# A change to a kernel

A Trainium2 kernel in Tile. Each change is traced through the code before it is run; then its result is given, and at the end why.

## The inputs

From the reference program:

~~~python
kernel_name = 'mk_xattn_ffn_d2_seqx_r8_3b5448'
~~~

The reference program's inputs, by name, type and shape:

~~~text
x: float32 [4, 256, 512]
ctx_4096: float32 [4, 1601, 512]
L0_xattn_Wq_d: float32 [512, 64]
L0_xattn_W_qk: float32 [64, 512]
L0_xattn_Wkv_d: float32 [512, 32]
L0_xattn_Wv_u: float32 [32, 512]
L0_ffn_weight_q: int32 [512, 512]
L0_ffn_scale: float32 [512, 4]
L0_ffn_zero_point: float32 [512, 4]
L0_ffn_bias: float32 [512]
L1_xattn_Wq: float32 [1536, 512]
L1_xattn_Wk: float32 [384, 512]
L1_xattn_Wv: float32 [384, 512]
L1_xattn_Wo: float32 [512, 1536]
L1_ffn_W: float32 [512, 512]
L1_ffn_b: float32 [512]
L1_ffn_A: float32 [512, 32]
L1_ffn_Bmat: float32 [32, 512]
L1_ffn_LiMEs: float32 [8, 32]
~~~

## The kernel

This version passes the check below. Lines that stand in the diff are not repeated here, as marked.

~~~python
import math
from contextlib import ExitStack
import concourse.bass as bass
import concourse.tile as tile
from concourse import bass_isa, mybir
from concourse._compat import with_exitstack
from concourse.masks import make_identity
F32 = mybir.dt.float32
I32 = mybir.dt.int32
AF = mybir.ActivationFunctionType
ALU = mybir.AluOpType
AX = mybir.AxisListType
P = 128
B, T, D = 4, 256, 512
S = 1601
NQ = T // P
NC = D // P
NT = B * NQ
LN_EPS = 1e-5
H0, L0 = 16, 32
LQ = 64
H1, KV, HD = 16, 4, 96
G = H1 // KV
S1 = T + S
R, E = 32, 8
LORA_SCALE = 16.0 / R
GATE_EPS = 1e-6
def splits(n, size):
    return [(a, min(size, n - a)) for a in range(0, n, size)]
@with_exitstack
def xattn_ffn_x2_kernel(
    ctx: ExitStack,
    tc: tile.TileContext,
    x: bass.AP,
    ctxT: bass.AP,
    wq_d: bass.AP,
    w_qk: bass.AP,
    wkv_d: bass.AP,
    wv_u: bass.AP,
    w0qT: bass.AP,
    scaleT: bass.AP,
    zeroT: bass.AP,
    b0: bass.AP,
    wqT: bass.AP,
    wkT: bass.AP,
    wvT: bass.AP,
    woT: bass.AP,
    w1T: bass.AP,
    b1: bass.AP,
    a_lo: bass.AP,
    b_lo: bass.AP,
    limes: bass.AP,
    limesT: bass.AP,
    out: bass.AP,
):
    nc = tc.nc
    const = ctx.enter_context(tc.tile_pool(name="const", bufs=1))
    big = ctx.enter_context(tc.tile_pool(name="big", bufs=1))
    work = ctx.enter_context(tc.tile_pool(name="work", bufs=2))
    small = ctx.enter_context(tc.tile_pool(name="small", bufs=4))
    psum = ctx.enter_context(
# ... lines 62 to 86 stand in the diff
        for c in range(NC):
            nc.sync.dma_start(out=t[:, c, :], in_=ctxT[b, c * P : (c + 1) * P, :])
        return t
    load_x(0)
    wq_d_sb = const.tile([P, NC, LQ], F32, name="wq_d_sb")
    nc.sync.dma_start(out=wq_d_sb, in_=wq_d.rearrange("(c p) n -> p c n", p=P))
    w_qk_sb = const.tile([LQ, H0, 4, L0], F32, name="w_qk_sb")
    for r in range(4):
        nc.sync.dma_start(
            out=w_qk_sb[:, :, r, :], in_=w_qk.rearrange("q (h l) -> q h l", l=L0)
        )
# ... lines 98 to 124 stand in the diff
        t = const.tile([P, k, n], F32, name=name)
# ... lines 126 to 135 stand in the diff
    nc.sync.dma_start(out=b_rows[0:R, :], in_=b_lo)
    nc.sync.dma_start(out=b_rows[R : R + 1, :], in_=b1)
    limesT_sb = const.tile([R, E], F32, name="limesT_sb")
    nc.sync.dma_start(out=limesT_sb, in_=limesT)
    limes_bd = const.tile([B * E, B, R], F32, name="limes_bd")
    nc.gpsimd.memset(limes_bd, 0.0)
    for b in range(B):
        nc.sync.dma_start(out=limes_bd[b * E : (b + 1) * E, b, :], in_=limes)
    zT = const.tile([R + 1, B * T], F32, name="zT")
# ... lines 145 to 151 stand in the diff
            nc.vector.bn_stats(st, xs[b * NQ + q])
            nc.vector.bn_aggr(mv[:, q, :], st)
        rstd = small.tile([P, NQ], F32, tag="rstd", name=f"rstd_{name}")
        nc.vector.tensor_scalar(rstd, mv[:, :, 1], LN_EPS, None, ALU.add)
        nc.gpsimd.tensor_tensor(rstd, rstd, neg_half, ALU.pow)
        for q in range(NQ):
            xn = ptile(f"xn_{name}_{q}")
            nc.vector.tensor_scalar(
                xn,
                xs[b * NQ + q],
                mv[:, q, 0:1],
                rstd[:, q : q + 1],
                ALU.subtract,
                ALU.mult,
            )
            tp = aux_psum(f"xn_tp_{name}_{q}")
            for c in range(NC):
                nc.tensor.transpose(
                    tp[:, c * P : (c + 1) * P], xn[:, c * P : (c + 1) * P], ident
                )
            nc.any.tensor_copy(
                xnT[:, :, q * P : (q + 1) * P],
# ... lines 174 to 240 stand in the diff
            nc.tensor.matmul(
                ps[:LQ, :T],
                lhsT=wq_d_sb[:, c, :],
                rhs=xnT[:, c, :],
                start=(c == 0),
                stop=(c == NC - 1),
# ... lines 247 to 277 stand in the diff
                ps = aux_psum(f"q0_ps_{b}_{hg}_{i}")
                for j in range(2):
                    h = hg * 4 + i * 2 + j
                    nc.tensor.matmul(
                        ps[:, j * T : (j + 1) * T],
                        lhsT=w_qk_sb[:, h, :, :].rearrange("q r l -> q (r l)"),
                        rhs=cqT,
# ... lines 285 to 323 stand in the diff
                    ps,
# ... lines 325 to 425 stand in the diff
    def l1_ffn(b):
        xnT = layernorm_T(b, f"f1_{b}")
        ps = aux_psum(f"z_ps_{b}")
        for c in range(NC):
            nc.tensor.matmul(
                ps[:R, :T],
                lhsT=a_sb[:, c, :],
                rhs=xnT[:, c, :],
                start=(c == 0),
                stop=(c == NC - 1),
            )
        nc.any.tensor_copy(zT[:R, b * T : (b + 1) * T], ps[:R, :T])
        ps = aux_psum(f"g_ps_{b}")
        for c in range(NC):
            nc.tensor.matmul(
                ps[:, :E],
                lhsT=xnT[:, c, 1:T:2],
                rhs=w1T_sb[:, c, :E],
                start=(c == 0),
                stop=False,
            )
        nc.tensor.matmul(
            ps[:, :E],
            lhsT=ones[R : R + 1, :],
            rhs=b_rows[R : R + 1, :E],
            start=False,
            stop=True,
        )
        nc.vector.tensor_copy(gate[:, 0, b, :], ps[:, :E])
        ps = aux_psum(f"d_ps_{b}")
        nc.tensor.matmul(
            ps[:, :E],
            lhsT=zT[:R, b * T + 1 : (b + 1) * T : 2],
            rhs=limesT_sb,
            start=True,
            stop=True,
        )
        nc.vector.tensor_copy(gate[:, 1, b, :], ps[:, :E])
        for q in range(NQ):
            ps = aux_psum(f"f1_ps_{b}_{q}")
            for c in range(NC):
                nc.tensor.matmul(
                    ps,
                    lhsT=xnT[:, c, q * P : (q + 1) * P],
                    rhs=w1T_sb[:, c, :],
                    start=(c == 0),
                    stop=(c == NC - 1),
                )
            xt = xs[b * NQ + q]
            nc.vector.tensor_tensor(xt, xt, ps, ALU.add)
    for b in range(B):
# ... lines 477 to 486 stand in the diff
    nc.gpsimd.partition_all_reduce(top, peak, P, bass_isa.ReduceOp.max)
    inv = small.tile([P, 2], F32, tag="inv", bufs=1, name="inv")
    nc.vector.tensor_scalar(inv, top, GATE_EPS, None, ALU.max)
    nc.vector.reciprocal(inv, inv)
    nc.vector.tensor_scalar(inv, inv, 0.5, None, ALU.mult)
    def gtile(name):
        return small.tile([P, B, E], F32, tag=name, bufs=1, name=name)
    def gcol(name):
        return small.tile([P, B], F32, tag=name, bufs=1, name=name)
    def wide(col):
        return col[:, :, None].to_broadcast([P, B, E])
    logits = gtile("logits")
    nc.vector.tensor_scalar(logits, gate[:, 0], inv[:, 0:1], None, ALU.mult)
    nc.vector.scalar_tensor_tensor(
        logits, gate[:, 1], inv[:, 1:2], logits, ALU.mult, ALU.add
    )
    lmax = gcol("lmax")
    nc.vector.tensor_reduce(lmax, logits, AX.X, ALU.max)
    nc.vector.tensor_tensor(logits, logits, wide(lmax), ALU.subtract)
    probs = gtile("probs")
    nc.scalar.activation(probs, logits, AF.Exp)
    psums = gcol("psums")
    nc.vector.tensor_reduce(psums, probs, AX.X, ALU.add)
    nc.vector.reciprocal(psums, psums)
    nc.vector.tensor_tensor(probs, probs, wide(psums), ALU.mult)
    ranked = gtile("ranked")
    for b in range(B):
        nc.vector.max(ranked[:, b, :], probs[:, b, :])
    sig = gtile("sig")
    nc.vector.tensor_tensor(
        sig, probs, ranked[:, :, 1:2].to_broadcast([P, B, E]), ALU.subtract
    )
    nc.scalar.activation(sig, sig, AF.Exp, scale=-2.0)
    nc.vector.tensor_scalar(sig, sig, 1.0, None, ALU.add)
    nc.vector.reciprocal(sig, sig)
    nc.vector.tensor_tensor(probs, probs, sig, ALU.mult)
    wsums = gcol("wsums")
    nc.vector.tensor_reduce(wsums, probs, AX.X, ALU.add)
    nc.vector.tensor_scalar(wsums, wsums, 1e-9, None, ALU.add)
    nc.vector.reciprocal(wsums, wsums)
    wts = ptile("wts")
    nc.gpsimd.memset(wts[:, :P], 0.0)
    nc.vector.tensor_tensor(
        wts[:, : B * E].rearrange("p (b e) -> p b e", b=B),
        probs,
        wide(wsums),
        ALU.mult,
# ... lines 534 to 540 stand in the diff
        nc.tensor.matmul(
            mix[:R, b * P : (b + 1) * P],
            lhsT=limes_bd[:, b, :],
            rhs=wtsT[: B * E, :P],
            start=True,
            stop=True,
        )
    pairs = zT[:R, :].rearrange("r (a s) -> r a s", s=2)
    nc.vector.scalar_tensor_tensor(
        pairs,
        pairs,
        LORA_SCALE,
        mix[:R, :, None].to_broadcast([R, B * P, 2]),
        ALU.mult,
        ALU.mult,
    )
    for t in range(NT):
        ps = aux_psum(f"out_ps_{t}")
        nc.tensor.matmul(
            ps,
            lhsT=zT[:, t * P : (t + 1) * P],
            rhs=b_rows[: R + 1, :],
# ... lines 563 to 570 stand in the diff
    import concourse.bacc as bacc
    from concourse.bass_utils import run_bass_kernel_spmd
    a = {k: np.asarray(v) for k, v in inputs.items()}
    ins = [
        ("x", a["x"].reshape(B * T, D)),
        ("ctxT", a["ctx_4096"].transpose(0, 2, 1)),
        ("wq_d", a["L0_xattn_Wq_d"]),
        ("w_qk", a["L0_xattn_W_qk"]),
        ("wkv_d", a["L0_xattn_Wkv_d"]),
        ("wv_u", a["L0_xattn_Wv_u"]),
        ("w0qT", a["L0_ffn_weight_q"].T),
        ("scaleT", a["L0_ffn_scale"].T),
        ("zeroT", a["L0_ffn_zero_point"].T),
        ("b0", a["L0_ffn_bias"].reshape(1, D)),
        ("wqT", a["L1_xattn_Wq"].T),
        ("wkT", a["L1_xattn_Wk"].T),
        ("wvT", a["L1_xattn_Wv"].T),
        ("woT", a["L1_xattn_Wo"].T),
        ("w1T", a["L1_ffn_W"].T),
        ("b1", a["L1_ffn_b"].reshape(1, D)),
        ("a_lo", a["L1_ffn_A"]),
        ("b_lo", a["L1_ffn_Bmat"]),
        ("limes", a["L1_ffn_LiMEs"]),
        ("limesT", a["L1_ffn_LiMEs"].T),
    ]
    nc = bacc.Bacc("TRN2", target_bir_lowering=False, num_devices=1)
    arrays, args = {}, []
    for name, v in ins:
        v = np.ascontiguousarray(v)
        arrays[f"in_{name}"] = v
        dt = mybir.dt.from_np(v.dtype)
        args.append(nc.dram_tensor(f"in_{name}", v.shape, dt, kind="ExternalInput").ap())
    args.append(nc.dram_tensor("out_0", (B * T, D), F32, kind="ExternalOutput").ap())
    with tile.TileContext(nc) as tc:
        xattn_ffn_x2_kernel(tc, *args)
    r = run_bass_kernel_spmd(nc, [arrays], core_ids=[0])
    return r.results[0]["out_0"].reshape(B, T, D)
~~~

## The check

Each version is built for the chip and then run in the instruction-level simulator with its race detector on. The run must end, and the outputs must be finite and agree with the reference within bounds. A version can fail by a data race, a semaphore race, a deadlock, NaN or inf, wrong values, a read of memory that it has not written, or a refusal by the build. The simulator fills memory that was never written with NaN and refuses most reads of bytes that still belong to an earlier tile. Tile gives a tile its slot at its first write; tiles of one tag take their slots in the order in which the code first writes them, while other ready work may be reordered; a deadlock over slots is found when the kernel is built.

## Change 1, to the kernel above

~~~diff
--- before.py
+++ after.py
@@ -62,25 +62,25 @@
         tc.tile_pool(name="psum", bufs=1, space=bass.MemoryType.PSUM)
     )
     def ptile(name):
-        return work.tile([P, 512], F32, tag="p", bufs=6, name=name)
-    def ttile(name):
-        return work.tile([P, 512], F32, tag="pt", bufs=5, name=name)
+        return work.tile([P, 512], F32, tag="p", bufs=2, name=name)
     def s_psum(name):
-        return psum.tile([P, 512], F32, tag="s", bufs=5, name=name)
+        return psum.tile([P, 4, T], F32, tag="s", bufs=2, name=name)
+    def o_psum(name):
+        return psum.tile([P, T], F32, tag="o", bufs=2, name=name)
     def aux_psum(name):
         return psum.tile([P, 512], F32, tag="aux", bufs=2, name=name)
-    def av_psum(name):
-        return psum.tile([P, 512], F32, tag="av", bufs=1, name=name)
     ident = const.tile([P, P], F32, name="ident")
     make_identity(nc, ident)
     ones = const.tile([P, P], F32, name="ones")
     nc.gpsimd.memset(ones, 1.0)
     neg_half = const.tile([P, NQ], F32, name="neg_half")
     nc.gpsimd.memset(neg_half, -0.5)
-    xs = [const.tile([P, D], F32, name=f"x_{t}") for t in range(NT)]
+    xs = {}
+    held = tc.dram_tile([NT * P, D], F32, name="held")
     def load_x(b):
         for q in range(NQ):
             t = b * NQ + q
+            xs[t] = work.tile([P, D], F32, tag="x", bufs=2 * NQ, name=f"x_{t}")
             nc.sync.dma_start(out=xs[t], in_=x[t * P : (t + 1) * P, :])
     def load_ctx(b):
         t = big.tile([P, NC, S], F32, tag="ctxT", name=f"ctxT_{b}")
@@ -98,27 +98,28 @@
     wkv_d_sb = const.tile([P, NC, L0], F32, name="wkv_d_sb")
     nc.sync.dma_start(out=wkv_d_sb, in_=wkv_d.rearrange("(c p) n -> p c n", p=P))
     first_ctx = load_ctx(0)
-    wv_bd = const.tile([P, 4, P], F32, name="wv_bd")
-    nc.gpsimd.memset(wv_bd, 0.0)
-    for j in range(4):
+    wv_h = const.tile([P, H0, 33], F32, name="wv_h")
+    nc.gpsimd.memset(wv_h, 0.0)
+    for r in (0, 64):
         nc.sync.dma_start(
-            out=wv_bd[j * L0 : (j + 1) * L0, :, j * 32 : (j + 1) * 32],
-            in_=wv_u.rearrange("l (g j d) -> l g j d", j=4, d=32)[:, :, j, :],
-        )
-    b_rows = const.tile([65, D], F32, name="b_rows")
-    nc.sync.dma_start(out=b_rows[64:65, :], in_=b0)
+            out=wv_h[r : r + L0, :, 0:32], in_=wv_u.rearrange("l (h d) -> l h d", d=32)
+        )
+        nc.gpsimd.memset(wv_h[r + 32 : r + 33, :, 32:33], 1.0)
+    b_rows = const.tile([R + 1, D], F32, name="b_rows")
+    b0_sb = const.tile([P, D], F32, name="b0_sb")
+    nc.sync.dma_start(out=b0_sb, in_=b0.to_broadcast([P, D]))
     w0T = const.tile([P, NC, D], F32, name="w0T")
     for c in range(NC):
-        raw = work.tile([P, 512], I32, tag="p", bufs=6, name=f"w0_raw_{c}")
+        raw = work.tile([P, 512], I32, tag="S", bufs=7, name=f"w0_raw_{c}")
         nc.sync.dma_start(out=raw, in_=w0qT[c * P : (c + 1) * P, :])
-        zb = ttile(f"w0_zero_{c}")
+        zb = ptile(f"w0_zero_{c}")
         nc.sync.dma_start(out=zb, in_=zeroT[c : c + 1, :].to_broadcast([P, D]))
-        sb = ttile(f"w0_scale_{c}")
+        sb = ptile(f"w0_scale_{c}")
         nc.sync.dma_start(out=sb, in_=scaleT[c : c + 1, :].to_broadcast([P, D]))
-        wf = ptile(f"w0_float_{c}")
+        wf = w0T[:, c, :]
         nc.vector.tensor_copy(wf, raw)
         nc.gpsimd.tensor_tensor(wf, wf, zb, ALU.subtract)
-        nc.gpsimd.tensor_tensor(w0T[:, c, :], wf, sb, ALU.mult)
+        nc.gpsimd.tensor_tensor(wf, wf, sb, ALU.mult)
     def load_weight(src, name):
         n = src.shape[1]
         k = src.shape[0] // P
@@ -126,10 +127,8 @@
         for c in range(k):
             nc.sync.dma_start(out=t[:, c, :], in_=src[c * P : (c + 1) * P, :])
         return t
+    wvT_sb = load_weight(wvT, "wvT_sb")
     wkT_sb = load_weight(wkT, "wkT_sb")
-    wqT_sb = load_weight(wqT, "wqT_sb")
-    wvT_sb = load_weight(wvT, "wvT_sb")
-    woT_sb = load_weight(woT, "woT_sb")
     w1T_sb = load_weight(w1T, "w1T_sb")
     a_sb = const.tile([P, NC, R], F32, name="a_sb")
     nc.sync.dma_start(out=a_sb, in_=a_lo.rearrange("(c p) r -> p c r", p=P))
@@ -145,7 +144,7 @@
     nc.gpsimd.memset(zT[R : R + 1, :], 1.0)
     gate = const.tile([P, 2, B, E], F32, name="gate")
     def layernorm_T(b, name):
-        xnT = work.tile([P, NC, T], F32, tag="xnT", bufs=1, name=f"xnT_{name}")
+        xnT = work.tile([P, NC, T], F32, tag="xnT", bufs=2, name=f"xnT_{name}")
         mv = small.tile([P, NQ, 2], F32, tag="mv", name=f"mv_{name}")
         for q in range(NQ):
             st = small.tile([P, 6], F32, tag="st", name=f"st_{name}_{q}")
@@ -174,67 +173,80 @@
                 tp.rearrange("p (c t) -> p c t", c=NC),
             )
         return xnT
-    def attend(name, nkeys, scores, values, width, av, slot, sums, head):
-        chunks = splits(nkeys, 512)
-        mx = small.tile([P, len(chunks)], F32, tag="mx", name=f"mx_{name}")
-        pss = []
-        for c, (k0, n) in enumerate(chunks):
-            ps = s_psum(f"s_{name}_{c}")
-            scores(ps, c, k0, n)
-            nc.vector.tensor_reduce(mx[:, c : c + 1], ps[:, :n], AX.X, ALU.max)
-            pss.append(ps)
-        nm = small.tile([P, 1], F32, tag="nm", name=f"nm_{name}")
-        nc.vector.tensor_reduce(nm, mx, AX.X, ALU.max, negate=True)
-        last = (nkeys - 1) // P
-        for c, (k0, n) in enumerate(chunks):
-            pe = ptile(f"p_{name}_{c}")
-            nc.scalar.activation(
-                pe[:, :n], pss[c][:, :n], AF.Exp, bias=nm, accum_out=sums[:, head, c : c + 1]
-            )
-            tp = aux_psum(f"tp_{name}_{c}")
-            pt = ttile(f"pt_{name}_{c}")
-            tiles = splits(n, P)
-            for i, (a, w) in enumerate(tiles):
-                nc.tensor.transpose(
-                    tp[:w, i * P : (i + 1) * P], pe[:, a : a + w], ident
-                )
-            full = n // P
-            if full:
-                nc.any.tensor_copy(pt[:, : full * P], tp[:, : full * P])
-            if n % P:
-                w = n % P
-                cols = slice(full * P, (full + 1) * P)
-                nc.any.tensor_copy(pt[:w, cols], tp[:w, cols])
-            for i, (a, w) in enumerate(tiles):
-                k = k0 // P + i
-                nc.tensor.matmul(
-                    av[:, slot * width : (slot + 1) * width],
-                    lhsT=pt[:w, i * P : (i + 1) * P],
-                    rhs=values(k, w),
-                    start=(k == 0),
-                    stop=(k == last),
-                )
-    def normalised(name, av, sums, nheads, width):
-        den = small.tile([P, nheads], F32, tag="den", name=f"den_{name}")
-        nc.vector.tensor_reduce(den, sums, AX.X, ALU.add)
-        nc.vector.reciprocal(den, den)
-        o = ptile(f"o_{name}")
-        n = nheads * width
-        nc.vector.tensor_tensor(
-            o[:, :n].rearrange("p (h d) -> p h d", h=nheads),
-            av[:, :n].rearrange("p (h d) -> p h d", h=nheads),
-            den[:, :, None].to_broadcast([P, nheads, width]),
-            ALU.mult,
-        )
-        tp = aux_psum(f"o_tp_{name}")
-        for i in range(n // P):
+    def softmax_T(name, groups, scores, scale):
+        tiles = []
+        mx = work.tile([P, 2, T], F32, tag="mx", bufs=2, name=f"mx_{name}")
+        for g, n in enumerate(groups):
+            ps = scores(g)
+            st = work.tile([P, 4, T], F32, tag="S", bufs=7, name=f"S_{name}_{g}")
+            nc.scalar.copy(st[:, :n, :], ps)
+            if g == 0:
+                nc.vector.tensor_tensor(mx, st[:, 0:2, :], st[:, 2:4, :], ALU.max)
+            else:
+                for a, w in splits(n, 2):
+                    nc.vector.tensor_tensor(
+                        mx[:, :w, :], mx[:, :w, :], st[:, a : a + w, :], ALU.max
+                    )
+            tiles.append(st)
+        nc.vector.tensor_tensor(mx[:, 0, :], mx[:, 0, :], mx[:, 1, :], ALU.max)
+        tp = aux_psum(f"mxT_{name}")
+        for q in range(NQ):
             nc.tensor.transpose(
-                tp[:, i * P : (i + 1) * P], o[:, i * P : (i + 1) * P], ident
-            )
-        oT = ttile(f"oT_{name}")
-        nc.any.tensor_copy(oT[:, :n], tp[:, :n])
-        return oT
-    def l0_attention(b, cT):
+                tp[:, q * P : (q + 1) * P], mx[:, 0, q * P : (q + 1) * P], ident
+            )
+        m = small.tile([P, NQ], F32, tag="m", name=f"m_{name}")
+        nc.vector.tensor_reduce(
+            m, tp[:, :T].rearrange("p (q k) -> p q k", q=NQ), AX.X, ALU.max
+        )
+        tp = aux_psum(f"mB_ps_{name}")
+        for q in range(NQ):
+            nc.tensor.transpose(
+                tp[:, q * P : (q + 1) * P], m[:, q : q + 1].to_broadcast([P, P]), ident
+            )
+        mb = work.tile([P, T], F32, tag="mB", bufs=2, name=f"mB_{name}")
+        nc.vector.tensor_copy(mb, tp[:, :T])
+        for st, n in zip(tiles, groups):
+            nc.vector.tensor_tensor(
+                st[:, :n, :],
+                st[:, :n, :],
+                mb[:, None, :].to_broadcast([P, n, T]),
+                ALU.subtract,
+            )
+            nc.scalar.activation(st[:, :n, :], st[:, :n, :], AF.Exp, scale=scale)
+        return tiles
+    FULL = S // P
+    DUP = (FULL + 1) * P - S
+    ctx_at = [t * P for t in range(FULL)] + [S - P]
+    NK0 = FULL + 1
+    def l0_latents(b, cT):
+        ps = aux_psum(f"ckv_ps_{b}")
+        ckvT = work.tile([P, 4, P], F32, tag="ckvT", bufs=1, name=f"ckvT_{b}")
+        for r in range(4):
+            for s in range(4):
+                t = 4 * s + r
+                if t >= NK0:
+                    continue
+                for c in range(NC):
+                    nc.tensor.matmul(
+                        ps[r * L0 : (r + 1) * L0, s * P : (s + 1) * P],
+                        lhsT=wkv_d_sb[:, c, :],
+                        rhs=cT[:, c, ctx_at[t] : ctx_at[t] + P],
+                        start=(c == 0),
+                        stop=(c == NC - 1),
+                    )
+        flat = ckvT.rearrange("p s k -> p (s k)")
+        nc.gpsimd.memset(ckvT[:, 3, :], 0.0)
+        nc.any.tensor_copy(flat[:, : 3 * P], ps[:, : 3 * P])
+        nc.any.tensor_copy(flat[0:L0, 3 * P :], ps[0:L0, 3 * P :])
+        ps = aux_psum(f"ckv_tp_{b}")
+        for s in range(4):
+            nc.tensor.transpose(ps[:, s * P : (s + 1) * P], ckvT[:, s, :], ident)
+        ckv = work.tile([P, 16, 2, L0], F32, tag="ckv", bufs=1, name=f"ckv_{b}")
+        nc.gpsimd.memset(ckv[:, :, 1, :], 1.0)
+        nc.any.tensor_copy(ckv[:, :, 0, :], ps.rearrange("p (t l) -> p t l", l=L0))
+        nc.gpsimd.memset(ckv[0:DUP, FULL, :, :], 0.0)
+        return ckvT, ckv
+    def l0_attention(b, ckvT, ckv):
         xnT = layernorm_T(b, f"a0_{b}")
         ps = aux_psum(f"cq_ps_{b}")
         for c in range(NC):
@@ -247,31 +259,8 @@
             )
         cqT = work.tile([LQ, T], F32, tag="cqT", bufs=1, name=f"cqT_{b}")
         nc.any.tensor_copy(cqT, ps[:LQ, :T])
-        keys = splits(S, 512)
-        ps = aux_psum(f"ckv_ps_{b}")
-        for r, (k0, n) in enumerate(keys):
-            for c in range(NC):
-                nc.tensor.matmul(
-                    ps[r * L0 : (r + 1) * L0, :n],
-                    lhsT=wkv_d_sb[:, c, :],
-                    rhs=cT[:, c, k0 : k0 + n],
-                    start=(c == 0),
-                    stop=(c == NC - 1),
-                )
-        ckvT = work.tile([P, 512], F32, tag="ckvT", bufs=1, name=f"ckvT_{b}")
-        rest = keys[-1][1]
-        nc.gpsimd.memset(ckvT[96:P, :], 0.0)
-        nc.any.tensor_copy(ckvT[0:96, :], ps[0:96, :])
-        nc.any.tensor_copy(ckvT[96:P, :rest], ps[96:P, :rest])
-        ps = aux_psum(f"ckv_tp_{b}")
-        for j in range(4):
-            nc.tensor.transpose(
-                ps[:, j * P : (j + 1) * P], ckvT[:, j * P : (j + 1) * P], ident
-            )
-        ckv = work.tile([P, 4, 4, L0], F32, tag="ckv", bufs=1, name=f"ckv_{b}")
-        nc.any.tensor_copy(ckv.rearrange("p j r l -> p (j r l)"), ps)
-        def values(k, w):
-            return ckv[:w, k % 4, k // 4, :]
+        order = [[0, 4, 1, 5], [2, 6, 3, 7], [8, 12, 9], [10, 11]]
+        groups = [len(o) for o in order]
         for hg in range(4):
             qr = work.tile([P, 4, T], F32, tag="q", bufs=2, name=f"q0_{b}_{hg}")
             for i in range(2):
@@ -285,39 +274,75 @@
                         start=True,
                         stop=True,
                     )
-                nc.vector.tensor_scalar(
-                    qr[:, 2 * i : 2 * i + 2, :].rearrange("p j t -> p (j t)"),
-                    ps,
-                    1.0 / math.sqrt(L0),
-                    None,
-                    ALU.mult,
+                nc.any.tensor_copy(
+                    qr[:, 2 * i : 2 * i + 2, :].rearrange("p j t -> p (j t)"), ps
                 )
+            oTs = []
+            for j in range(4):
+                h = hg * 4 + j
+                pss = {}
+                def scores(g):
+                    if g % 2 == 0:
+                        for e in (g, g + 1):
+                            pss[e] = s_psum(f"s0_{b}_{h}_{e}")
+                        for s in (2 * (g // 2), 2 * (g // 2) + 1):
+                            for r in range(4):
+                                t = 4 * s + r
+                                if t >= NK0:
+                                    continue
+                                e = g + r // 2
+                                rows = slice(r * L0, (r + 1) * L0)
+                                nc.tensor.matmul(
+                                    pss[e][:, 2 * (r % 2) + s % 2, :],
+                                    lhsT=ckvT[rows, s, :],
+                                    rhs=qr[rows, j, :],
+                                    start=True,
+                                    stop=True,
+                                )
+                    ps = pss[g]
+                    return ps[:, 0:4:2, :] if g == 3 else ps[:, : groups[g], :]
+                tiles = softmax_T(f"0_{b}_{h}", groups, scores, 1.0 / math.sqrt(L0))
+                po = o_psum(f"o0_{b}_{h}")
+                for par in range(2):
+                    run = [(e, i) for e in range(4) for i in range(groups[e])]
+                    run = [(e, i) for e, i in run if order[e][i] % 2 == par]
+                    for k, (e, i) in enumerate(run):
+                        nc.tensor.matmul(
+                            po[64 * par : 64 * par + 64, :],
+                            lhsT=ckv[:, order[e][i], :, :].rearrange("p o l -> p (o l)"),
+                            rhs=tiles[e][:, i, :],
+                            start=(k == 0),
+                            stop=(k == len(run) - 1),
+                        )
+                oT = work.tile([P, T], F32, tag="oT0", bufs=4, name=f"oT0_{b}_{h}")
+                nc.any.tensor_copy(oT, po)
+                oTs.append(oT)
             for q in range(NQ):
-                av = av_psum(f"av0_{b}_{hg}_{q}")
-                sums = small.tile([P, 4, 4], F32, tag="sums", name=f"sum0_{b}_{hg}_{q}")
+                ps = aux_psum(f"vu_ps_{b}_{hg}_{q}")
                 for j in range(4):
-                    def scores(ps, c, k0, n):
-                        rows = slice(c * L0, (c + 1) * L0)
-                        nc.tensor.matmul(
-                            ps[:, :n],
-                            lhsT=qr[rows, j, q * P : (q + 1) * P],
-                            rhs=ckvT[rows, :n],
-                            start=True,
-                            stop=True,
-                        )
-                    attend(
-                        f"0_{b}_{hg}_{q}_{j}", S, scores, values, L0, av, j, sums, j
+                    nc.tensor.matmul(
+                        ps[:, j * 33 : (j + 1) * 33],
+                        lhsT=oTs[j][:, q * P : (q + 1) * P],
+                        rhs=wv_h[:, hg * 4 + j, :],
+                        start=True,
+                        stop=True,
                     )
-                oT = normalised(f"0_{b}_{hg}_{q}", av, sums, 4, L0)
-                ps = aux_psum(f"vu_ps_{b}_{hg}_{q}")
-                nc.tensor.matmul(
-                    ps[:, :P], lhsT=oT[:, :P], rhs=wv_bd[:, hg, :], start=True, stop=True
+                ov = ps[:, : 4 * 33].rearrange("p (h d) -> p h d", h=4)
+                den = small.tile([P, 4], F32, tag="den", name=f"den_{b}_{hg}_{q}")
+                nc.vector.reciprocal(den, ov[:, :, 32])
+                o = small.tile([P, 4, 32], F32, tag="o0", bufs=1, name=f"o0n_{b}_{hg}_{q}")
+                nc.vector.tensor_tensor(
+                    o, ov[:, :, 0:32], den[:, :, None].to_broadcast([P, 4, 32]), ALU.mult
                 )
                 xt = xs[b * NQ + q][:, hg * P : (hg + 1) * P]
-                nc.vector.tensor_tensor(xt, xt, ps[:, :P], ALU.add)
+                nc.gpsimd.tensor_tensor(
+                    xt, xt, o.rearrange("p h d -> p (h d)"), ALU.add
+                )
     def l0_ffn(b):
         xnT = layernorm_T(b, f"f0_{b}")
         for q in range(NQ):
+            xt = xs[b * NQ + q]
+            nc.gpsimd.tensor_tensor(xt, xt, b0_sb, ALU.add)
             ps = aux_psum(f"f0_ps_{b}_{q}")
             for c in range(NC):
                 nc.tensor.matmul(
@@ -325,101 +350,127 @@
                     lhsT=xnT[:, c, q * P : (q + 1) * P],
                     rhs=w0T[:, c, :],
                     start=(c == 0),
-                    stop=False,
+                    stop=(c == NC - 1),
                 )
+            nc.vector.tensor_tensor(xt, xt, ps, ALU.add)
+    NK1 = NK0 + NQ
+    VW = HD + 1
+    def new_v(b):
+        v = work.tile([P, NK1, KV, VW], F32, tag="v", bufs=1, name=f"v_{b}")
+        nc.gpsimd.memset(v[:, :, :, HD:VW], 1.0)
+        return v
+    def values(b, v, t, src, a):
+        ps = aux_psum(f"v_ps_{b}_{t}")
+        for c in range(NC):
             nc.tensor.matmul(
-                ps, lhsT=ones[64:65, :], rhs=b_rows[64:65, :], start=False, stop=True
-            )
-            xt = xs[b * NQ + q]
-            nc.vector.tensor_tensor(xt, xt, ps, ALU.add)
-    def l1_attention(b, cT):
+                ps[:, : KV * HD],
+                lhsT=src[:, c, a : a + P],
+                rhs=wvT_sb[:, c, :],
+                start=(c == 0),
+                stop=(c == NC - 1),
+            )
+        nc.any.tensor_copy(
+            v[:, t, :, 0:HD], ps[:, : KV * HD].rearrange("p (k d) -> p k d", k=KV)
+        )
+        if t == FULL:
+            nc.gpsimd.memset(v[0:DUP, t, :, :], 0.0)
+    def new_keys(b, kv):
+        return work.tile([HD, S1], F32, tag="kT", bufs=2, name=f"kT_{b}_{kv}")
+    def keys(b, kv, kT, src, a, w, at):
+        ps = aux_psum(f"k_ps_{b}_{kv}_{at}")
+        for c in range(NC):
+            nc.tensor.matmul(
+                ps[:HD, :w],
+                lhsT=wkT_sb[:, c, kv * HD : (kv + 1) * HD],
+                rhs=src[:, c, a : a + w],
+                start=(c == 0),
+                stop=(c == NC - 1),
+            )
+        nc.any.tensor_copy(kT[:, at : at + w], ps[:HD, :w])
+    def ctx_keys(b, kv, cT):
+        kT = new_keys(b, kv)
+        for a, w in splits(S, 512):
+            keys(b, kv, kT, cT, a, w, a)
+        return kT
+    def l1_attention(b, cT, v, kTs):
         xnT = layernorm_T(b, f"a1_{b}")
-        tiles = [(xnT, a, w) for a, w in splits(T, P)]
-        tiles += [(cT, a, w) for a, w in splits(S, P)]
-        NK = len(tiles)
+        for q in range(NQ):
+            values(b, v, NK0 + q, xnT, q * P)
+        key_at = ctx_at + [S + q * P for q in range(NQ)]
+        groups = [4, 4, 4, 3]
         for kv in range(KV):
-            cols = slice(kv * HD, (kv + 1) * HD)
-            kT = work.tile([HD, S1], F32, tag="kT", bufs=2, name=f"kT_{b}_{kv}")
-            runs = [(xnT, 0, T, 0)] + [(cT, a, w, T + a) for a, w in splits(S, 512)]
-            for src, a, w, at in runs:
-                ps = aux_psum(f"k_ps_{b}_{kv}_{at}")
-                for c in range(NC):
-                    nc.tensor.matmul(
-                        ps[:HD, :w],
-                        lhsT=wkT_sb[:, c, cols],
-                        rhs=src[:, c, a : a + w],
-                        start=(c == 0),
-                        stop=(c == NC - 1),
-                    )
-                nc.any.tensor_copy(kT[:, at : at + w], ps[:HD, :w])
+            wq = work.tile([P, NC, G * HD], F32, tag="wq", bufs=1, name=f"wq_{b}_{kv}")
+            nc.sync.dma_start(
+                out=wq,
+                in_=wqT.rearrange("(c p) n -> p c n", p=P)[
+                    :, :, kv * G * HD : (kv + 1) * G * HD
+                ],
+            )
+            wo = work.tile([HD, G, D], F32, tag="wo", bufs=1, name=f"wo_{b}_{kv}")
+            nc.sync.dma_start(
+                out=wo,
+                in_=woT[kv * G * HD : (kv + 1) * G * HD, :].rearrange(
+                    "(g d) n -> d g n", d=HD
+                ),
+            )
+            kT = kTs[kv] if kv < len(kTs) else ctx_keys(b, kv, cT)
+            keys(b, kv, kT, xnT, 0, T, S)
             qT = work.tile([HD, G, T], F32, tag="q", bufs=2, name=f"q1_{b}_{kv}")
             for i in range(G // 2):
                 ps = aux_psum(f"q1_ps_{b}_{kv}_{i}")
                 for j in range(2):
-                    h = kv * G + 2 * i + j
+                    g = 2 * i + j
                     for c in range(NC):
                         nc.tensor.matmul(
                             ps[:HD, j * T : (j + 1) * T],
-                            lhsT=wqT_sb[:, c, h * HD : (h + 1) * HD],
+                            lhsT=wq[:, c, g * HD : (g + 1) * HD],
                             rhs=xnT[:, c, :],
                             start=(c == 0),
                             stop=(c == NC - 1),
                         )
-                nc.vector.tensor_scalar(
+                nc.any.tensor_copy(
                     qT[:, 2 * i : 2 * i + 2, :].rearrange("p j t -> p (j t)"),
                     ps[:HD, :],
-                    1.0 / math.sqrt(HD),
-                    None,
-                    ALU.mult,
                 )
-            v = work.tile([P, NK, HD], F32, tag="v", bufs=2, name=f"v_{b}_{kv}")
-            for k0 in range(0, NK, 5):
-                ps = aux_psum(f"v_ps_{b}_{kv}_{k0}")
-                for i in range(5):
-                    src, a, w = tiles[k0 + i]
-                    for c in range(NC):
+            oT = work.tile([HD, G, T], F32, tag="oT1", bufs=1, name=f"oT1_{b}_{kv}")
+            for g in range(G):
+                name = f"1_{b}_{kv}_{g}"
+                def scores(e):
+                    ps = s_psum(f"s{name}_{e}")
+                    for i in range(groups[e]):
+                        a = key_at[4 * e + i]
                         nc.tensor.matmul(
-                            ps[:w, i * HD : (i + 1) * HD],
-                            lhsT=src[:, c, a : a + w],
-                            rhs=wvT_sb[:, c, cols],
-                            start=(c == 0),
-                            stop=(c == NC - 1),
-                        )
-                full = 5 if k0 + 5 < NK else 4
-                nc.any.tensor_copy(
-                    v[:, k0 : k0 + full, :].rearrange("p k d -> p (k d)"),
-                    ps[:, : full * HD],
-                )
-                if full < 5:
-                    w = tiles[-1][2]
-                    nc.any.tensor_copy(v[:w, NK - 1, :], ps[:w, full * HD : 5 * HD])
-            def values(k, w):
-                return v[:w, k, :]
-            for q in range(NQ):
-                av = av_psum(f"av1_{b}_{kv}_{q}")
-                sums = small.tile([P, 4, 4], F32, tag="sums", name=f"sum1_{b}_{kv}_{q}")
-                for g in range(G):
-                    def scores(ps, c, k0, n):
-                        nc.tensor.matmul(
-                            ps[:, :n],
-                            lhsT=qT[:, g, q * P : (q + 1) * P],
-                            rhs=kT[:, k0 : k0 + n],
+                            ps[:, i, :],
+                            lhsT=kT[:, a : a + P],
+                            rhs=qT[:, g, :],
                             start=True,
                             stop=True,
                         )
-                    attend(
-                        f"1_{b}_{kv}_{q}_{g}", S1, scores, values, HD, av, g, sums, g
+                    return ps[:, : groups[e], :]
+                tiles = softmax_T(name, groups, scores, 1.0 / math.sqrt(HD))
+                po = o_psum(f"o{name}")
+                for t in range(NK1):
+                    nc.tensor.matmul(
+                        po[:VW, :],
+                        lhsT=v[:, t, kv, :],
+                        rhs=tiles[t // 4][:, t % 4, :],
+                        start=(t == 0),
+                        stop=(t == NK1 - 1),
                     )
-                oT = normalised(f"1_{b}_{kv}_{q}", av, sums, G, HD)
+                rr = small.tile([P, T], F32, tag="rr", bufs=1, name=f"rr{name}")
+                nc.vector.reciprocal(rr[HD:VW, :], po[HD:VW, :])
+                rb = small.tile([HD, T], F32, tag="rb", bufs=1, name=f"rb{name}")
+                nc.gpsimd.partition_broadcast(rb, rr[HD:VW, :], HD)
+                nc.vector.tensor_tensor(oT[:, g, :], po[:HD, :], rb, ALU.mult)
+            for q in range(NQ):
                 ps = aux_psum(f"wo_ps_{b}_{kv}_{q}")
-                n = G * HD // P
-                for i in range(n):
+                for g in range(G):
                     nc.tensor.matmul(
                         ps,
-                        lhsT=oT[:, i * P : (i + 1) * P],
-                        rhs=woT_sb[:, kv * n + i, :],
-                        start=(i == 0),
-                        stop=(i == n - 1),
+                        lhsT=oT[:, g, q * P : (q + 1) * P],
+                        rhs=wo[:, g, :],
+                        start=(g == 0),
+                        stop=(g == G - 1),
                     )
                 xt = xs[b * NQ + q]
                 nc.vector.tensor_tensor(xt, xt, ps, ALU.add)
@@ -477,10 +528,17 @@
         if b:
             load_x(b)
         cT = load_ctx(b) if b else first_ctx
-        l0_attention(b, cT)
+        ckvT, ckv = l0_latents(b, cT)
+        l0_attention(b, ckvT, ckv)
+        v = new_v(b)
+        for t in range(NK0):
+            values(b, v, t, cT, ctx_at[t])
+        kTs = [ctx_keys(b, kv, cT) for kv in range(2)]
         l0_ffn(b)
-        l1_attention(b, cT)
+        l1_attention(b, cT, v, kTs)
         l1_ffn(b)
+        for t in range(b * NQ, (b + 1) * NQ):
+            nc.sync.dma_start(out=held[t * P : (t + 1) * P, :], in_=xs[t])
     peak = small.tile([P, 2], F32, tag="peak", bufs=1, name="peak")
     nc.vector.tensor_reduce(peak, gate, AX.XY, ALU.max, apply_absolute_value=True)
     top = small.tile([P, 2], F32, tag="top", bufs=1, name="top")
@@ -534,7 +592,7 @@
     )
     ps = aux_psum("wts_tp")
     nc.tensor.transpose(ps[:, :P], wts[:, :P], ident)
-    wtsT = ttile("wtsT")
+    wtsT = ptile("wtsT")
     nc.vector.tensor_copy(wtsT[: B * E, :P], ps[: B * E, :P])
     mix = aux_psum("mix")
     for b in range(B):
@@ -563,8 +621,9 @@
             start=True,
             stop=True,
         )
-        y = ptile(f"y_{t}")
-        nc.vector.tensor_tensor(y, xs[t], ps, ALU.add)
+        y = work.tile([P, D], F32, tag="x", bufs=2 * NQ, name=f"y_{t}")
+        nc.sync.dma_start(out=y, in_=held[t * P : (t + 1) * P, :])
+        nc.vector.tensor_tensor(y, y, ps, ALU.add)
         nc.sync.dma_start(out=out[t * P : (t + 1) * P, :], in_=y)
 def kernel(**inputs):
     import numpy as np
~~~

### Trace

1. Hunks in order.
- Helpers: tag "p" goes to 2 slots, "pt" and "av" go; PSUM "s" becomes [P,4,T] x2, new "o" x2; `xs` move to work tag "x" (4 slots); DRAM `held`.
- Constants: `wv_h` [P,16,33], `b_rows` 33 rows, `b0_sb`; `raw` on tag "S"; dequantisation in place in `w0T`.
- `wqT_sb` and `woT_sb` removed.
- `xnT` gets 2 slots.
- `softmax_T` and `l0_latents` replace `attend` and `normalised`.
- `l0_attention`: row-tiled score matmuls, column-tiled `po`, `oT0`, `wv_h` matmul.
- `l0_ffn` bias on GpSimd; new helpers for `v` and `kT`; new `wq`, `wo`, `oT1`, `rr`, `rb`.
- Main loop spills `xs` to `held`; the tail reloads it into `y`.

2. PSUM. An "s" tile is 4·256·4 = 4096 B, 2 banks, times 2 = 4; "o" pads to 1 bank, times 2; "aux" 2. The total is 8 of 8 banks. Each score matmul writes 256 columns at offset 0, 1024, 2048 or 3072 B, inside one bank.

3. SBUF bytes per partition.
- const: ident 512, ones 512, neg_half 8, wq_d 1024, w_qk 8192, wkv_d 512, wv_h 2112, b_rows 2048, b0_sb 2048, w0T 8192, wvT 6144, wkT 6144, w1T 8192, a_sb 512, limesT 32, limes_bd 512, zT 4096, gate 256 = 51048.
- big: 4·1601·4 = 25616.
- work: p 4096, x 8192, S 7·4096 = 28672, xnT 8192, mx 4096, mB 2048, ckvT 2048, ckv 4096, cqT 1024, q 8192, oT0 4096, v 15·4·97·4 = 23280, kT 2·7428 = 14856, wq 6144, wo 8192, oT1 4096 = 131320.
- small: rr 1024, rb 1024, o0 512, four gtiles 128 each (logits, probs, ranked, sig) = 512, with mv, st, rstd, m, den, gcols and scalars padded to 32 B about 900; near 3970.
- Sum about 211950, plus under 150 B of padding. The Trainium skill, "SBUF — State Buffer", gives about 208 KiB usable, 212992 B. It fits by roughly 900 B; the exact builder limit is not printed.

4. Row tiles in l0 scores. Do two row tiles share a bank? `pss[e][:, 2*(r%2) + s%2, :]` with `e = g + r//2`: r=0 uses tile g bank 0, r=1 tile g bank 1, r=2 and r=3 tile g+1 banks 0 and 1. The two s values sharing a bank have the same `rows`. On the next use of a slot, e=2 follows e=0 with the same row-to-bank map, and the slot is handed on only after the ScalarE copy. Each bank keeps one row tile.

5. Index map. g=0: tile 0 slots hold t = 0,4,1,5; tile 1 holds 2,6,3,7. g=2: s=2 gives t=8,9 in slots 0,2 of tile 2 and 10,11 in slots 0,2 of tile 3; s=3 gives only t=12, slot 1 of tile 2. `order` matches [8,12,9] and [10,11], and `ps[:, 0:4:2, :]` picks slots 0 and 2. Only written slots are read. Two matmuls with `start=True` in one bank each form a whole group, so clearing bits leaves data alone.

6. `l0_latents`. FULL=12, DUP=63, last key tile at 1473. Groups run one at a time, c=0..3, in quadrant r, columns s·128; these are column tiles with all 128 rows. PSUM columns 384.. are written for r=0 only, and `flat[0:L0, 3*P:]` reads just those; the memset covers the rest of `ckvT[:, 3, :]`. The transpose puts (s,r,l) at column s·128+r·32+l = t·32+l. Keys 1473..1535 repeat tile 11, and `memset(ckv[0:DUP, FULL], 0)` zeroes both values and ones for them; their scores only repeat in the max.

7. `softmax_T`. Group of 3: splits (0,2),(2,1), within `mx`. The max over partitions comes by transposing, reducing, then transposing `m[:, q:q+1].to_broadcast([P,P])`, giving out[i,p]=m[p], the max of query q·128+p. Exp(scale·(s−m)) equals the old pre-scaled form. Is the stride-0 operand of a transpose legal? The Trainium skill does not say. Four "S" tiles live per head against 7 slots; head h+1's fourth tile waits for head h's value matmuls, which need nothing later.

8. `po` in l0. Parity 0 keys go to partitions 0..63, parity 1 to 64..127: different quadrants, each group opened by `start=(k == 0)`. Rows 0..31 hold latents and rows 32..63 sums. `wv_h` rows 0..31 and 64..95 hold Wv, rows 32 and 96 of column 32 hold 1, so the 128-row contraction adds both halves and column 32 is the denominator. `oT0` has 4 slots for the 4 live `oTs`. The GpSimd add has `xt` and `o` both in SBUF.

9. `l0_ffn`. The bias add follows the layernorm reads of `xt` in program order, a write-after-read that Tile tracks. Start-up "p": `zb` and `sb` take both slots; `zb` frees after the subtract and `sb` after the multiply. `xn` for b=0 follows them on that tag without a cycle. `b_rows` users reach row 32 only.

10. `kT` slots. kv 0 and 1 fill both slots before `l0_ffn`; kv=2's first write waits for kv=0's scores, written earlier in the code. Its aux tile is behind kv=1's in tag order, and kv=1 needs nothing from kv=2. Columns 0..1600 come from `ctx_keys`, 1601..1856 from `keys(..., S)`; `key_at` ends at 1729+128 = 1857. `v` tiles 0..12, 13, 14 are all written, ones included, in the order of `key_at`; 4+4+4+3 = 15.

11. Batch turnover. `ctxT` for b+1 waits on kv=3 keys of b; `v`, `wq`, `wo`, `oT1` each wait on earlier readers. "x" holds batches b and b+1; the spill frees them. `held` is a tracked DRAM tile, so the reload into `y` waits on the spill, covering the DMA read-after-write the Trainium skill warns of in "DMA: Bandwidth & Descriptors".

12. l1 normalisation. `po[:97]`, row 96 is the sum; `reciprocal(rr[96:97], po[96:97])` starts on a quadrant. `partition_broadcast(rb, rr[HD:VW], HD)` is SBUF only; whether a source at partition 96 is allowed, the Trainium skill does not say. The multiply has one PSUM input. `wo[d,g,:]` matches head kv·4+g.

13. Weighing. No fault follows from the printed lines. Open risks, ranked: the 900 B SBUF margin, the broadcast source at partition 96 and the stride-0 transpose operand, all build refusals. The riskiest new access is the row-tiled score write, closed by `pss[e][:, 2 * (r % 2) + s % 2, :]`. The forecast is a pass.

Verdict before the run: it passes the check (chance of passing: 62 in 100).

### Result

The version passed the check. It also gave the right result on a Trainium2 chip.

## Why change 1 passed

A near version failed with a data race:

~~~text
PsumBankConflict: PSUM bank conflict (core 0): PE WRITE(s0_0_0_3_304) and the earlier PE WRITE(s0_0_0_3_304) both use PSUM bank 4, partitions 0-31, and nothing orders them: the earlier instruction is PE instruction #84 and engine PE is only synchronized with PE instructions through #80. PSUM collision: two Tensor Engine matmuls from different row tiles (stationary operands at SBUF partitions 64 and 96, tiling mode 32x128) write the same PSUM bank quadrant (partitions 0-127 and 0-127) without ordering. The PE array runs different row tiles of one tiling mode concurrently; on trn2 this is NRT error 1004 (PSUM_COLLISION) at 4 or more fp32 columns per matmul and silently wrong sums at 1-2 column [cut]
~~~

From that version to this one:

~~~diff
--- before.py
+++ after.py
@@ -180,5 +180,5 @@
             ps = scores(g)
             st = work.tile([P, 4, T], F32, tag="S", bufs=7, name=f"S_{name}_{g}")
-            nc.scalar.copy(st[:, :n, :], ps[:, :n, :])
+            nc.scalar.copy(st[:, :n, :], ps)
             if g == 0:
                 nc.vector.tensor_tensor(mx, st[:, 0:2, :], st[:, 2:4, :], ALU.max)
@@ -260,11 +260,6 @@
         cqT = work.tile([LQ, T], F32, tag="cqT", bufs=1, name=f"cqT_{b}")
         nc.any.tensor_copy(cqT, ps[:LQ, :T])
-        def tile_of(g, j):
-            return 4 * (2 * (g // 2) + j % 2) + 2 * (g % 2) + j // 2
-        groups = [4, 4, 4, 2]
-        order = [[tile_of(g, j) for j in range(4)] for g in range(3)]
-        order[2] = [8, 12, 9]
-        order.append([10, 11])
-        groups = [4, 4, 3, 2]
+        order = [[0, 4, 1, 5], [2, 6, 3, 7], [8, 12, 9], [10, 11]]
+        groups = [len(o) for o in order]
         for hg in range(4):
             qr = work.tile([P, 4, T], F32, tag="q", bufs=2, name=f"q0_{b}_{hg}")
@@ -299,5 +294,5 @@
                                 rows = slice(r * L0, (r + 1) * L0)
                                 nc.tensor.matmul(
-                                    pss[e][:, order[e].index(t), :],
+                                    pss[e][:, 2 * (r % 2) + s % 2, :],
                                     lhsT=ckvT[rows, s, :],
                                     rhs=qr[rows, j, :],
@@ -305,5 +300,6 @@
                                     stop=True,
                                 )
-                    return pss[g]
+                    ps = pss[g]
+                    return ps[:, 0:4:2, :] if g == 3 else ps[:, : groups[g], :]
                 tiles = softmax_T(f"0_{b}_{h}", groups, scores, 1.0 / math.sqrt(L0))
                 po = o_psum(f"o0_{b}_{h}")
@@ -451,5 +447,5 @@
                             stop=True,
                         )
-                    return ps
+                    return ps[:, : groups[e], :]
                 tiles = softmax_T(name, groups, scores, 1.0 / math.sqrt(HD))
                 po = o_psum(f"o{name}")
~~~

The easiest place to break is the layer-0 score write, where four row tiles (`rows = slice(r * L0, (r + 1) * L0)`) write PSUM. The deciding rule is in both the message and the Trainium skill, "PSUM — Partial Sum Buffer": matmuls from different row tiles of one tiling mode must not write one bank quadrant unordered.

An "s" tile has four slots of 1024 B, so slots 0 and 1 share a bank, as do slots 2 and 3. `pss[e][:, 2 * (r % 2) + s % 2, :]` with `e = g + r // 2` gives each r its own bank.

The near version wrote to `order[e].index(t)`. For tiles 0 to 2 this gives the same slots. For `[10, 11]` it puts t=10 (r=2, partition 64) in slot 0 and t=11 (r=3, partition 96) in slot 1, which share one bank. That matches the message: tile `s0_0_0_3_304`, stationary operands at partitions 64 and 96, bank 4.

Here t=11 lands in slot 2, and `ps[:, 0:4:2, :]` with `nc.scalar.copy(st[:, :n, :], ps)` reads only the two written slots. This version was also right on a chip. No chip run of the near version is shown; at 256 columns per matmul, the page's measurement points to error 1004.

The trace in hindsight. Steps 4 and 5 decided it: they mapped each row tile to its own bank and followed t=10 and t=11 to slots 0 and 2, the place where the near version failed.

Step 3 rested on an estimate for the small pool and on an unprinted builder limit. Step 11 assumed that Tile tracks `held`, which no printed line shows.

The result settles the three open doubts. The build accepted the SBUF total, the stride-0 transpose operand and the `partition_broadcast` source at partition 96, and the chip run gave right values with them.

To carry over. When row-tiled matmuls share a multi-bank PSUM tile, map every (row tile, slot) pair to its 2 KiB bank and check that no bank gets two row tiles without ordering. Check the short last group separately, since packing its slots tightly can join two row tiles in one bank.
